# Layer-1 matmul order in the tensor queue (x product ahead of the aggregate product) and earlier window-start reads in the sync queue

A Trainium2 kernel in raw Bass, reviewed for correctness before it was run.

## The reference

~~~python
import numpy as np
import jax
import jax.numpy as jnp
def _softmax(x, axis=-1):
    return jax.nn.softmax(x, axis=axis)
def _gelu(x):
    return jax.nn.gelu(x, approximate=True)
def _silu(x):
    return jax.nn.silu(x)
def _sigmoid(x):
    return jax.nn.sigmoid(x)
def _layernorm(x, axis=-1, eps=1e-05):
    m = jnp.mean(x, axis=axis, keepdims=True)
    v = jnp.var(x, axis=axis, keepdims=True)
    return (x - m) / jnp.sqrt(v + eps)
def _scatter_add(tgt, idx, src, axis=0):
    return tgt.at[idx].add(src)
def _segment_sum(src, seg, n):
    return jax.ops.segment_sum(src, seg, n)
kernel_name = 'mk_gnn_resnorm_d1_gnn_r64_1c26e5'
def setup_inputs(seed: int=0):
    np.random.seed(seed)
    _w = jnp.asarray
    def _rec_inputs():
        import jax
        import jax.numpy as jnp
        _gk = jax.random.key(seed)
        x = -0.0005121 + 1.001 * jax.random.normal(jax.random.fold_in(_gk, 1), (50000, 64), jnp.float32)
        src = jax.random.randint(jax.random.fold_in(_gk, 2), (25000,), 0, 50000, jnp.int32)
        dst = jax.random.randint(jax.random.fold_in(_gk, 3), (25000,), 0, 50000, jnp.int32)
        _o = jnp.argsort(dst, stable=True)
        src = src[_o]
        dst = dst[_o]
        edge_attr_64 = -9.77346e-05 + 0.999888 * jax.random.normal(jax.random.fold_in(_gk, 12), (25000, 64), jnp.float32)
        return (x, src, dst, edge_attr_64)
    x, src, dst, edge_attr_64 = _rec_inputs()
    def _L0_gnn_setup():
        import jax, jax.numpy as jnp
        import numpy as np
        N_NODES = 50000
        key = jax.random.key(seed)
        ks = jax.random.split(key, 8)
        d = 64
        n_edges = 12500
        h = 256
        in_dim = 3 * d
        return {'node_feat': jax.random.normal(ks[0], (N_NODES, d), dtype=jnp.float32), 'edge_feat': jax.random.normal(ks[1], (n_edges, d), dtype=jnp.float32), 'senders': jax.random.randint(ks[2], (n_edges,), 0, N_NODES, dtype=jnp.int32), 'receivers': jax.random.randint(ks[3], (n_edges,), 0, N_NODES, dtype=jnp.int32), 'W1': jax.random.normal(ks[4], (in_dim, h), dtype=jnp.float32) * (1.0 / np.sqrt(in_dim)), 'b1': jnp.zeros((h,), dtype=jnp.float32), 'W2': jax.random.normal(ks[5], (h, d), dtype=jnp.float32) * (1.0 / np.sqrt(h)), 'b2': jnp.zeros((d,), dtype=jnp.float32)}
    _L0_gnn_all = _L0_gnn_setup()
    _L0_gnn_in = {k: v for k, v in _L0_gnn_all.items() if k in ('W1', 'b1', 'W2', 'b2')}
    del _L0_gnn_all
    return {'x': x, 'src': src, 'dst': dst, 'edge_attr_64': edge_attr_64, 'L0_gnn_W1': _L0_gnn_in['W1'], 'L0_gnn_b1': _L0_gnn_in['b1'], 'L0_gnn_W2': _L0_gnn_in['W2'], 'L0_gnn_b2': _L0_gnn_in['b2']}
def reference(x, src, dst, edge_attr_64, L0_gnn_W1, L0_gnn_b1, L0_gnn_W2, L0_gnn_b2):
    import jax
    import jax.numpy as jnp
    def _L0_gnn_ref(node_feat, edge_feat, senders, receivers, W1, b1, W2, b2):
        import jax, jax.numpy as jnp
        import numpy as np
        N_NODES = 50000
        in_agg = jax.ops.segment_sum(edge_feat, receivers, num_segments=N_NODES)
        out_agg = jax.ops.segment_sum(edge_feat, senders, num_segments=N_NODES)
        upd_in = jnp.concatenate([in_agg, out_agg, node_feat], axis=1)
        hcat = jax.nn.relu(upd_in @ W1 + b1)
        return hcat @ W2 + b2
    x = _layernorm(x + _L0_gnn_ref(x, edge_attr_64, src, dst, L0_gnn_W1, L0_gnn_b1, L0_gnn_W2, L0_gnn_b2), axis=-1)
    return x
_drawn_inputs = setup_inputs
def setup_inputs(seed=0):
    import zlib
    import numpy as np
    out = dict(_drawn_inputs(seed))
    spreads = {'L0_gnn_b1': (0.0, 0.1), 'L0_gnn_b2': (0.0, 0.1)}
    factors = {}
    for name, (base, spread) in spreads.items():
        noise = np.random.default_rng([zlib.crc32(name.encode()), seed]).standard_normal(out[name].shape)
        drawn = base * np.exp(spread * noise) if base else spread * noise
        out[name] = jnp.asarray(drawn.astype(out[name].dtype))
    for name, factor in factors.items():
        out[name] = (out[name] * factor).astype(out[name].dtype)
    return out
~~~

## The kernel before

This version passed the check below.

Parts that the change does not touch are left out, as marked.

~~~python
import concourse.bass as bass
from concourse import mybir
from contextlib import ExitStack
ALU = mybir.AluOpType
ACT = mybir.ActivationFunctionType
F32 = mybir.dt.float32
F16 = mybir.dt.float16
I32 = mybir.dt.int32
AX_X = mybir.AxisListType.X
P = 128
D = 64
H = 256
N_NODES = 50000
N_EDGES = 25000
MACRO = 4 * P
MACROS = 98
N_PAD = MACROS * MACRO
BINS = N_PAD // P
ET = -(-N_EDGES // P)
E_PAD = ET * P
ROW = D + 2
TRASH = N_PAD
EPS = 1e-5
STEP = 14
PAIRS = STEP // 2
STEPS = ET // STEP
HALVES = [(0, 6), (6, STEP)]
BC = BINS // 4
PART = 3 * STEP
CUTS = [0] + [STEP + c for c in range(0, ET - STEP, PART)] + [ET]
PARTS = list(zip(CUTS[:-1], CUTS[1:]))
LOAD_PARTS = len(PARTS)
BAND = 32
BANDS = P // BAND
BAND_DMAS = 4
ROOM = [(0, 2, 1), (2, 6, 2), (6, 9, 3), (9, STEPS, BANDS)]
INIT_PARTS = 7
INIT_TILES = BINS // INIT_PARTS
FULL = 1 << 17
def gnn_kernel(nc, x, x_cols, src, dst, dst_next, edge, w1, b1, w2, b2, out):
    in_rows = nc.dram_tensor("in_rows", [N_PAD + P, ROW], F32)
    out_rows = nc.dram_tensor("out_rows", [N_PAD + P, ROW], F32)
    tables = [out_rows, in_rows]
    with ExitStack() as ctx:
        def sb(name, shape, dt=F32):
            return ctx.enter_context(nc.sbuf_tensor(name, shape, dt))
        def psum(name, shape, dt=F32):
            return ctx.enter_context(nc.psum_tensor(name, shape, dt))
        def sem(name):
            return ctx.enter_context(nc.semaphore(name))
        ident = sb("ident", [P, P])
        earlier = sb("earlier", [P, P])
        iota_row = sb("iota_row", [P, P])
        w_agg = sb("w_agg", [P, H])
        w_x = sb("w_x", [P, H])
        w_2 = sb("w_2", [P, 2, D])
        b_1 = sb("b_1", [P, 2])
# ... lines 58 to 93 left out
        unfit = sb("unfit", [1, 1], I32)
        window_start = sb("window_start", [1, BINS], I32)
        edge_part = [sb(f"edge_part{n}", [P, PART * D]) for n in range(2)]
        init = sb("init", [P, INIT_TILES, ROW])
# ... lines 98 to 110 left out
        hot = [[sb(f"hot{j}{b}", [P, 4, P]) for b in range(2)] for j in range(2)]
        agg_T = [sb(f"agg_T{b}", [P, MACRO]) for b in range(2)]
        x_T = [sb(f"x_T{b}", [P, MACRO // 2]) for b in range(2)]
        hid = [sb(f"hid{b}", [P, 2, MACRO]) for b in range(2)]
        xb = [sb(f"xb{b}", [P, 4, D]) for b in range(2)]
# ... lines 116 to 122 left out
        mean = [sb(f"mean{b}", [P, 4]) for b in range(2)]
        var_d = [sb(f"var_d{b}", [P, 4]) for b in range(2)]
        std = [sb(f"std{b}", [P, 4]) for b in range(2)]
        shift = [sb(f"shift{b}", [P, 4]) for b in range(2)]
        rstd = [sb(f"rstd{b}", [P, 4]) for b in range(2)]
        y_t = [sb(f"y_t{b}", [P, 4, D]) for b in range(2)]
        ps_agg = [psum(f"ps_agg{b}", [P, MACRO]) for b in range(2)]
        ps_hid = [psum(f"ps_hid{b}", [P, 2, MACRO]) for b in range(2)]
        ps_yT = psum("ps_yT", [P, MACRO])
        ps_y = psum("ps_y", [P, 4, P])
        ps_rank = [ps_yT, ps_y[:].rearrange("p j n -> p (j n)")]
        weights_in = sem("weights_in")
        ends_in = sem("ends_in")
        edges_in = [sem(f"edges_in{n}") for n in range(LOAD_PARTS)]
        zeros_made = sem("zeros_made")
        band_zeroed = [sem(f"band_zeroed{band}") for band in range(BANDS)]
        packed_ready = sem("packed_ready")
        edges_packed = sem("edges_packed")
        in_stored = sem("in_stored")
        prep_chain = sem("prep_chain")
        triangles = sem("triangles")
        hot_made = sem("hot_made")
        ranked = sem("ranked")
        pair_counted = sem("pair_counted")
        rank_read = sem("rank_read")
        slot_chain = sem("slot_chain")
        slots_made = sem("slots_made")
        rows_hot = sem("rows_hot")
        rows_picked = sem("rows_picked")
        start_chain = sem("start_chain")
        starts_turned = sem("starts_turned")
        staged = sem("staged")
        slot_made = sem("slot_made")
        scatters_begun = sem("scatters_begun")
        scattered = [sem(f"scattered{i}") for i in range(STEP)]
        worst_ready = sem("worst_ready")
        worst_turned = sem("worst_turned")
        verdict_chain = sem("verdict_chain")
        unfit_ready = sem("unfit_ready")
        tables_ready = sem("tables_ready")
        in_rows_new = sem("in_rows_new")
        consts = sem("consts")
        init_made = sem("init_made")
        table_settled = [sem("out_settled"), sem("in_settled")]
        idx_wide_ready = [sem(f"idx_wide_ready{j}") for j in range(2)]
        idx_row_ready = [sem(f"idx_row_ready{j}") for j in range(2)]
        same_ready = [sem(f"same_ready{j}") for j in range(2)]
        dup_chain = [sem(f"dup_chain{j}") for j in range(2)]
        additions_begun = sem("additions_begun")
        sums_ready = [sem(f"sums_ready{j}") for j in range(2)]
        stage_ready = [sem(f"stage_ready{j}") for j in range(2)]
        x_in = [sem(f"x_in{b}") for b in range(2)]
        out_rows_in = [sem(f"out_rows_in{b}") for b in range(2)]
        in_rows_in = [sem(f"in_rows_in{b}") for b in range(2)]
        local_ready = sem("local_ready")
        out_hot_ready = sem("out_hot_ready")
        agg_ready = sem("agg_ready")
        agg_copied = sem("agg_copied")
        hid_crossed = sem("hid_crossed")
        hid_ready = sem("hid_ready")
        relu_done = sem("relu_done")
        yT_ready = sem("yT_ready")
        yT_copied = sem("yT_copied")
        y_ready = sem("y_ready")
        part_added = sem("part_added")
        xb_ready = sem("xb_ready")
        res_ready = sem("res_ready")
        stats_ready = sem("stats_ready")
        mv_chain = sem("mv_chain")
        mv_ready = sem("mv_ready")
        std_ready = sem("std_ready")
        rstd_ready = sem("rstd_ready")
        shift_ready = sem("shift_ready")
        y_done = sem("y_done")
        stored = [sem(f"stored{b}") for b in range(2)]
        INIT = (INIT_PARTS + 1) * 16
        HALF = MACROS // 2
        block = ctx.enter_context(nc.Block())
        @block.sync
        def _(sp):
            for k, e in enumerate((src, dst, dst_next)):
                sp.dma_start(ends_i[:, k, :], e.rearrange("(p t) -> p t", p=P)).then_inc(ends_in, 16)
            edge_parts = edge.rearrange("(p t) d -> p (t d)", p=P)
            def load_edges(n):
                lo, hi = PARTS[n]
                if n >= 2:
                    sp.wait_ge(edges_packed, n - 1)
                sp.dma_start(edge_part[n % 2][:, 0:(hi - lo) * D], edge_parts[:, lo * D:hi * D]).then_inc(edges_in[n], 16)
            load_edges(0)
            sp.wait_ge(band_zeroed[0], BAND_DMAS * 16)
            load_edges(1)
            sp.dma_start(w_agg[:], w1[0:P, :]).then_inc(weights_in, 16)
            for half in range(2):
                sp.dma_start(w_x[half * D:(half + 1) * D, :], w1[P:P + D, :]).then_inc(weights_in, 16)
            sp.dma_start(w_2[:], w2.rearrange("(c p) d -> p c d", p=P)).then_inc(weights_in, 16)
            with nc.allow_non_contiguous_dma(reason="256 values"):
                sp.dma_start(b_1[:], b1.rearrange("(c p) -> p c", p=P)).then_inc(weights_in, 16)
            sp.dma_start(b_2[:], b2.rearrange("(o d) -> o d", o=1).to_broadcast([P, D])).then_inc(weights_in, 16)
            sp.wait_ge(packed_ready, 2)
            in_parts = in_rows[0:E_PAD, :].rearrange("(p t) d -> p (t d)", p=P)
            for n, (lo, hi) in enumerate(PARTS):
                sp.wait_ge(edges_packed, n + 1)
                if n:
                    sp.wait_ge(scattered[0], (hi // STEP - 1) * 16)
                sp.dma_start(in_parts[:, lo * ROW:hi * ROW], packed_rows[:, lo * ROW:hi * ROW]).then_inc(in_stored, 16)
                if n + 2 < LOAD_PARTS:
                    load_edges(n + 2)
            sp.wait_ge(in_stored, LOAD_PARTS * 16)
            sp.wait_ge(unfit_ready, 1)
            with sp.If(sp.value_load(unfit[0:1, 0:1], min_val=0, max_val=1) > 0):
                sp.wait_ge(tables_ready, 1)
                sp.sem_inc(in_rows_new, 1)
            def load_in_rows(k, b):
                m = k * 2 + b
                starts = nc.values_load_multi_w_load_instructions(window_start[0:1, bass.ds(m * 4, 4)], engines=(mybir.EngineType.SP,), min_val=0, max_val=N_PAD - P)[1]
                for j in range(4):
                    sp.dma_start(rows_t[1][b][:, j, :], in_rows[bass.ds(starts[j], P), :]).then_inc(in_rows_in[b], 16)
            def load_out_rows(k, b):
                m = k * 2 + b
                sp.dma_start(rows_t[0][b][:].rearrange("p j d -> p (j d)"), out_rows[bass.ds(m * MACRO, MACRO), :].rearrange("(p j) d -> p (j d)", p=P)).then_inc(out_rows_in[b], 16)
            def load_rows(k, b):
                m = k * 2 + b
                sp.wait_ge(agg_ready, m - 1)
                sp.wait_ge(out_hot_ready, m - 1)
                load_out_rows(k, b)
                load_in_rows(k, b)
            load_in_rows(0, 0)
            load_in_rows(0, 1)
            sp.wait_ge(tables_ready, 1)
            load_out_rows(0, 0)
            load_out_rows(0, 1)
            load_rows(1, 0)
            load_rows(1, 1)
            with sp.Fori(2, HALF) as k:
                for b in range(2):
                    load_rows(k, b)
        @block.gpsimd
        def _(pool):
            nc.gpsimd.memset(ident[:], 0.0).then_inc(init_made, 1)
            nc.gpsimd.memset(earlier[:], 1.0).then_inc(init_made, 1)
            nc.gpsimd.memset(before[:], 1.0).then_inc(init_made, 1)
            nc.gpsimd.memset(not_before[:], 1.0).then_inc(init_made, 1)
            nc.gpsimd.memset(ones[:], 1.0).then_inc(triangles, 1)
            nc.gpsimd.iota(tile_first[:], [[P, BINS]], base=0, channel_multiplier=0, allow_small_or_imprecise_dtypes=True).then_inc(triangles, 1)
            nc.gpsimd.iota(tile_first_col[:], [[BC * P, 4]], base=0, channel_multiplier=P, allow_small_or_imprecise_dtypes=True).then_inc(triangles, 1)
            nc.gpsimd.memset(row_length[:], float(ET)).then_inc(triangles, 1)
            nc.gpsimd.memset(one_col[:], 1.0).then_inc(triangles, 1)
            nc.gpsimd.iota(bin_iota[:], [[1, BINS]], base=0, channel_multiplier=0, allow_small_or_imprecise_dtypes=True).then_inc(triangles, 1)
            pool.wait_ge(init_made, 4)
            nc.gpsimd.affine_select(out=before[:], in_=before[:], compare_op=ALU.is_gt, fill=0.0, base=0, pattern=[[1, P]], channel_multiplier=-1).then_inc(triangles, 1)
            nc.gpsimd.affine_select(out=not_before[:], in_=not_before[:], compare_op=ALU.is_ge, fill=0.0, base=0, pattern=[[-1, P]], channel_multiplier=1).then_inc(triangles, 1)
            nc.gpsimd.affine_select(out=ident[:], in_=ident[:], compare_op=ALU.not_equal, fill=1.0, base=0, pattern=[[-1, P]], channel_multiplier=1).then_inc(consts, 1)
            nc.gpsimd.affine_select(out=earlier[:], in_=earlier[:], compare_op=ALU.is_gt, fill=0.0, base=0, pattern=[[-1, P]], channel_multiplier=1).then_inc(consts, 1)
            nc.gpsimd.memset(eps[:], EPS).then_inc(consts, 1)
            nc.gpsimd.memset(stage[0][:], 0.0).then_inc(consts, 1)
            nc.gpsimd.memset(stage[1][:], 0.0).then_inc(consts, 1)
            nc.gpsimd.iota(iota_row[:], [[1, P]], base=0, channel_multiplier=0, allow_small_or_imprecise_dtypes=True).then_inc(consts, 1)
            for b in range(2):
                nc.gpsimd.iota(base[b][:], [[P, 4]], base=b * MACRO, channel_multiplier=0, allow_small_or_imprecise_dtypes=True).then_inc(consts, 1)
            nc.gpsimd.iota(trash_row[:], [[0, 1]], base=TRASH, channel_multiplier=1, allow_small_or_imprecise_dtypes=True).then_inc(consts, 1)
            def scatter(u, i):
                t = u * STEP + i
                pool.wait_ge(staged, t + 1)
                pool.wait_ge(slot_made, t + 1)
                pool.sem_inc(scatters_begun, 1)
                nc.gpsimd.indirect_dma_start(
                    out=out_rows[:, :], out_offset=bass.IndirectOffsetOnAxis(ap=slot[i][:], axis=0),
                    in_=staged_rows[i][:], in_offset=None, bounds_check=N_PAD - 1, oob_is_err=False).then_inc(scattered[i], 16)
            for first, end, bands in ROOM:
                for band in range(bands):
                    pool.wait_ge(band_zeroed[band], BAND_DMAS * 16)
                with pool.Fori(first, end) as u:
                    for i in range(STEP):
                        scatter(u, i)
            for i in range(STEP):
                pool.wait_ge(scattered[i], 16 * STEPS)
            pool.wait_ge(in_stored, LOAD_PARTS * 16)
            def add_all():
                nc.gpsimd.memset(init[:], 0.0).then_inc(init_made, 1)
                pool.wait_ge(init_made, 5)
                nc.gpsimd.iota(init[:, :, D:D + 1], [[0, INIT_TILES]], base=0, channel_multiplier=1, allow_small_or_imprecise_dtypes=True).then_inc(init_made, 1)
                nc.gpsimd.iota(window_start[:], [[P, BINS]], base=0, channel_multiplier=0).then_inc(init_made, 1)
                for q in range(INIT_PARTS):
                    lo = q * INIT_TILES * P
                    if q:
                        for j in range(2):
                            pool.wait_ge(table_settled[j], 16 * q)
                    nc.gpsimd.iota(init[:, :, D + 1:D + 2], [[P, INIT_TILES]], base=lo, channel_multiplier=1, allow_small_or_imprecise_dtypes=True).then_inc(init_made, 1)
                    pool.wait_ge(init_made, 8 + q)
                    rows = slice(lo, lo + INIT_TILES * P)
                    pool.dma_start(tables[0][rows, :].rearrange("(m p j) d -> p m (j d)", p=P, j=4), init[:].rearrange("p (m j) d -> p m (j d)", j=4)).then_inc(table_settled[0], 16)
                    pool.dma_start(tables[1][rows, :].rearrange("(c p) d -> p c d", p=P), init[:]).then_inc(table_settled[1], 16)
                for j in range(2):
                    pool.dma_start(tables[j][TRASH:TRASH + P, :], init[:, 0, :]).then_inc(table_settled[j], 16)
                with pool.Fori(0, ET) as t:
                    for j in range(2):
# ... lines 319 to 322 left out
                        nc.gpsimd.indirect_dma_start(
                            out=tables[j][:, :], out_offset=bass.IndirectOffsetOnAxis(ap=row_index[j][:], axis=0),
                            in_=stage[j][:], in_offset=None, compute_op=ALU.add).then_inc(table_settled[j], 16)
                for j in range(2):
                    pool.wait_ge(table_settled[j], INIT + 16 * ET)
            pool.wait_ge(unfit_ready, 1)
            with pool.If(pool.value_load(unfit[0:1, 0:1], min_val=0, max_val=1) > 0):
                add_all()
            pool.sem_inc(tables_ready, 1)
            pool.wait_ge(weights_in, 6 * 16)
            def step(k, b, first=False):
                m = k * 2 + b
                pool.wait_ge(x_in[b], k * 32 + 32)
                if not first:
                    pool.wait_ge(res_ready, m - 1)
# ... lines 338 to 344 left out
        def _(dve):
# ... lines 346 to 363 left out
            AHEAD = 3
            def bin_hots(u, q, first=False):
                if not first:
                    dve.wait_ge(pair_counted, (u - 1) * PAIRS + q + 1)
                for i in (2 * q, 2 * q + 1):
                    t = u * STEP + i
                    nc.vector.tensor_scalar(bin_hot[i][:], bin_iota[:], bins[:, bass.ds(t, 1)], None, ALU.is_equal).then_inc(hot_made, 1)
            def read_ranks(u, q, first=False):
                for i in (2 * q, 2 * q + 1):
                    t = u * STEP + i
# ... lines 374 to 378 left out
                    nc.vector.tensor_tensor_reduce(out=bin_junk[i % 4][:], in0=ps_rank[i % 2][:, 0:BINS], in1=bin_hot[i][:], scale=1.0, scalar=0.0, op0=ALU.mult, op1=ALU.add, accum_out=rank[:, i:i + 1]).then_inc(rank_read, 1)
            def place(u, q, bands, first=False):
                for half, (lo, hi) in enumerate(HALVES):
                    if hi != 2 * q + 2:
                        continue
                    cols = slice(lo, hi)
                    n = u * 2 + half
                    dve.wait_ge(rank_read, u * STEP + hi)
                    if not first:
# ... lines 388 to 391 left out
                    dve.wait_ge(slot_chain, n * 2 + 2)
                    nc.vector.tensor_tensor(slots[:, bass.ds(u * STEP + lo, hi - lo)], placed[:, cols], bin_base[:, bass.ds(u * STEP + lo, hi - lo)], ALU.add).then_inc(slots_made, 1)
            for q in range(AHEAD):
                bin_hots(0, q, True)
# ... lines 396 to 419 left out
            for c in range(4):
                dve.wait_ge(rows_picked, c + 1)
                nc.vector.tensor_scalar(smaller[:, c, :], ps_hid[c // 2][0:BC, c % 2, 0:ET], tile_first_col[:, c:c + 1], None, ALU.is_lt).then_inc(start_chain, 1)
            dve.wait_ge(start_chain, 4)
            nc.vector.tensor_reduce(smaller_count[:], smaller[:], AX_X, ALU.add).then_inc(start_chain, 1)
            dve.wait_ge(start_chain, 5)
            for c in range(4):
                bank = ps_hid[c // 2][0:BC, c % 2, :]
                nc.vector.scalar_tensor_tensor(out=start_col[:, c:c + 1], in0=smaller_count[:, c:c + 1], scalar=bank[:, ET:ET + 1], in1=bank[:, ET + 1:ET + 2], op0=ALU.mult, op1=ALU.add).then_inc(start_chain, 1)
            dve.wait_ge(starts_turned, 1)
            nc.vector.tensor_copy(first_edge[0:1, 0:BINS], ps_agg[0][0:1, 0:BINS]).then_inc(verdict_chain, 1)
            dve.wait_ge(verdict_chain, 2)
            nc.vector.tensor_tensor(sizes[:], first_edge[0:1, 1:BINS + 1], first_edge[0:1, 0:BINS], ALU.subtract).then_inc(verdict_chain, 1)
            nc.vector.tensor_scalar(window_start[:], first_edge[0:1, 0:BINS], float(E_PAD - P), None, ALU.min).then_inc(verdict_chain, 1)
            dve.wait_ge(verdict_chain, 4)
            nc.vector.tensor_reduce(verdict[:, 0:1], sizes[:], AX_X, ALU.max).then_inc(verdict_chain, 1)
# ... lines 436 to 441 left out
            dve.wait_ge(worst_turned, 1)
            nc.vector.tensor_reduce(verdict[:, 1:2], ps_hid[0][0:1, 0, 0:P], AX_X, ALU.max).then_inc(verdict_chain, 1)
            dve.wait_ge(verdict_chain, 8)
            nc.vector.scalar_tensor_tensor(out=verdict[:, 2:3], in0=verdict[:, 0:1], scalar=float(-P), in1=verdict[:, 1:2], op0=ALU.add, op1=ALU.max).then_inc(verdict_chain, 1)
            dve.wait_ge(verdict_chain, 9)
            nc.vector.tensor_scalar(unfit[:], verdict[:, 2:3], 0.0, None, ALU.is_gt).then_inc(unfit_ready, 1)
            def add_all():
# ... lines 449 to 452 left out
                with dve.Fori(0, ET) as t:
                    for j in range(2):
                        nc.vector.tensor_copy(idx_wide[j][:], table_row[j][:, bass.ds(t, 1)].to_broadcast([P, P])).then_inc(idx_wide_ready[j], 1)
                    for j in range(2):
                        dve.wait_ge(idx_row_ready[j], t + 1)
                        nc.vector.tensor_scalar(same[j][:], ps_hid[j][:, 0, 0:P], idx_wide[j][:, 0:1], None, ALU.is_equal).then_inc(same_ready[j], 1)
                        dve.wait_ge(same_ready[j], t + 1)
                        nc.vector.tensor_tensor_reduce(out=junk[:], in0=same[j][:], in1=earlier[:], scale=1.0, scalar=0.0, op0=ALU.mult, op1=ALU.add, accum_out=dup[j][:, 0:1]).then_inc(dup_chain[j], 1)
# ... lines 461 to 467 left out
            dve.wait_ge(unfit_ready, 1)
            with dve.If(dve.value_load(unfit[0:1, 0:1], min_val=0, max_val=1) > 0):
                add_all()
            dve.wait_ge(consts, 9)
            def in_hots(k, b, first=False):
                m = k * 2 + b
                dve.wait_ge(in_rows_in[b], k * 64 + 64)
# ... lines 475 to 486 left out
            def agg_copy(k, b):
                m = k * 2 + b
                dve.wait_ge(agg_ready, m + 1)
                nc.vector.tensor_copy(agg_T[b][:], ps_agg[b][:]).then_inc(agg_copied, 1)
            def norm(k, b, first=False):
                m = k * 2 + b
                dve.wait_ge(y_ready, m + 1)
# ... lines 494 to 510 left out
                nc.vector.tensor_tensor(var_d[b][:], both[b][:, :, 1], apart_sq[b][:], ALU.add).then_inc(mv_ready, 1)
            def scales(k, b, first=False):
                m = k * 2 + b
                dve.wait_ge(std_ready, m + 1)
# ... lines 515 to 551 left out
        def _(act):
            act.wait_ge(zeros_made, 1)
            slots_of = out_rows[0:N_PAD, :].rearrange("(m s) d -> m (s d)", s=MACRO)
            def clear(band):
                for q in range(BAND_DMAS):
# ... lines 557 to 560 left out
            act.wait_ge(packed_ready, 2)
            def stage_rows(u, i, first=False):
                t = u * STEP + i
                if not first:
                    act.wait_ge(scattered[i], u * 16)
                nc.scalar.copy(staged_rows[i][:], packed[:, bass.ds(t, 1), :].rearrange("p o d -> p (o d)")).then_inc(staged, 1)
                act.wait_ge(slots_made, u * 2 + (1 if i < HALVES[0][1] else 2))
                nc.scalar.copy(slot[i][:], slots[:, bass.ds(t, 1)]).then_inc(slot_made, 1)
            for n, (lo, hi) in enumerate(PARTS):
                if 0 < n < BANDS:
# ... lines 571 to 581 left out
            def add_all():
                with act.Fori(0, ET) as t:
                    for j in range(2):
                        act.wait_ge(sums_ready[j], t + 1)
                        act.wait_ge(table_settled[j], t * 16 + INIT)
                        nc.scalar.copy(stage[j][:, 0:D], ps_hid[j][:, 1, 0:D]).then_inc(stage_ready[j], 1)
            act.wait_ge(unfit_ready, 1)
            with act.If(act.value_load(unfit[0:1, 0:1], min_val=0, max_val=1) > 0):
                add_all()
            act.wait_ge(consts, 9)
            act.wait_ge(weights_in, 6 * 16)
            def load_x(k, b, first=False):
                m = k * 2 + b
                if not first:
                    act.wait_ge(hid_ready, m - 1)
                    act.wait_ge(xb_ready, m - 1)
                act.dma_start(x_T[b][:], x_cols[:, bass.ds(m * (MACRO // 2), MACRO // 2)]).then_inc(x_in[b], 16)
                act.dma_start(x_t[b][:].rearrange("p j d -> p (j d)"), x[bass.ds(m * MACRO, MACRO), :].rearrange("(p j) d -> p (j d)", p=P)).then_inc(x_in[b], 16)
            def relu(k, b):
                m = k * 2 + b
                act.wait_ge(hid_ready, m + 1)
                for c in range(2):
                    last = nc.scalar.activation(hid[b][:, c, :], ps_hid[b][:, c, :], ACT.Relu, bias=b_1[:, c:c + 1])
                last.then_inc(relu_done, 1)
            def stds(k, b):
                m = k * 2 + b
                act.wait_ge(mv_ready, m + 1)
                nc.scalar.activation(std[b][:], var_d[b][:], ACT.Sqrt, bias=eps[:], scale=1.0 / D).then_inc(std_ready, 1)
            def finish(k, b, first=False):
                m = k * 2 + b
                act.wait_ge(shift_ready, m + 1)
# ... lines 613 to 617 left out
            def store(k, b):
                m = k * 2 + b
                act.wait_ge(y_done, m + 1)
                act.dma_start(out[bass.ds(m * MACRO, MACRO), :].rearrange("(p j) d -> p (j d)", p=P), y_t[b][:].rearrange("p j d -> p (j d)")).then_inc(stored[b], 16)
            def y_copy(k, b):
                m = k * 2 + b
# ... lines 624 to 668 left out
            for b in range(2):
                act.wait_ge(stored[b], 16 * HALF)
        @block.tensor
        def _(pe):
            def count(bank, lhsT, rhs, start=False):
                return nc.tensor.matmul(bank, lhsT, rhs, start=start, stop=True, skip_group_check=True)
            def rank_pair(u, q, first=False):
                even, odd = 2 * q, 2 * q + 1
                t = u * STEP + even
                pe.wait_ge(hot_made, t + 2)
                count(ps_rank[0][:, 0:BINS], before[:], bin_hot[even][:], first).then_inc(ranked, 1)
                count(ps_rank[1][:, 0:BINS], ones[:], bin_hot[even][:], first)
                count(ps_rank[1][:, 0:BINS], before[:], bin_hot[odd][:]).then_inc(ranked, 1)
                pe.wait_ge(rank_read, t + 1)
                count(ps_rank[0][:, 0:BINS], not_before[:], bin_hot[even][:])
                count(ps_rank[0][:, 0:BINS], ones[:], bin_hot[odd][:])
                pe.wait_ge(rank_read, t + 2)
                count(ps_rank[1][:, 0:BINS], not_before[:], bin_hot[odd][:]).then_inc(pair_counted, 1)
            pe.wait_ge(triangles, 8)
            pe.wait_ge(consts, 9)
            for q in range(PAIRS):
                rank_pair(0, q, q == 0)
            with pe.Fori(1, STEPS) as u:
                for q in range(PAIRS):
                    rank_pair(u, q)
            pe.wait_ge(rows_hot, 2)
            for c in range(4):
                bank = ps_hid[c // 2][0:BC, c % 2, :]
                tiles = slice(c * BC, (c + 1) * BC)
                nc.tensor.matmul(bank[:, 0:ET], row_hot[:, tiles], ends[:, 1, :], start=True, stop=True)
                nc.tensor.matmul(bank[:, ET:ET + 1], row_hot[:, tiles], one_col[:], start=True, stop=True)
                nc.tensor.matmul(bank[:, ET + 1:ET + 2], next_below[:, tiles], row_length[:], start=True, stop=True).then_inc(rows_picked, 1)
            pe.wait_ge(start_chain, 9)
            for c in range(4):
                last = nc.tensor.matmul(ps_agg[0][0:1, c * BC:(c + 1) * BC], start_col[:, c:c + 1], ident[0:BC, 0:BC], start=True, stop=True)
            last.then_inc(starts_turned, 1)
            pe.wait_ge(worst_ready, 1)
            nc.tensor.transpose(ps_hid[0][:, 0, 0:P], worst_wide[:], ident[:]).then_inc(worst_turned, 1)
            def add_all():
                pe.wait_ge(edges_packed, LOAD_PARTS)
                with pe.Fori(0, ET) as t:
                    for j in range(2):
                        pe.wait_ge(idx_wide_ready[j], t + 1)
                        nc.tensor.transpose(ps_hid[j][:, 0, 0:P], idx_wide[j][:], ident[:]).then_inc(idx_row_ready[j], 1)
                    for j in range(2):
                        pe.wait_ge(same_ready[j], t + 1)
                        nc.tensor.matmul(ps_hid[j][:, 1, 0:D], same[j][:], packed[:, bass.ds(t, 1), 0:D].rearrange("p o d -> p (o d)"), start=True, stop=True).then_inc(sums_ready[j], 1)
                    for j in range(2):
                        pe.wait_ge(stage_ready[j], t + 1)
            pe.wait_ge(unfit_ready, 1)
            with pe.If(pe.value_load(unfit[0:1, 0:1], min_val=0, max_val=1) > 0):
                add_all()
            pe.wait_ge(weights_in, 6 * 16)
            def gather(k, b, first=False):
                m = k * 2 + b
                pe.wait_ge(out_hot_ready, m + 1)
                if not first:
                    pe.wait_ge(agg_copied, m - 1)
                for j in range(4):
                    for side in range(2):
                        half = slice(D, P) if side == 0 else slice(0, D)
                        mm = nc.tensor.matmul(ps_agg[b][half, j * P:(j + 1) * P], rows_t[side][b][:, j, 0:D], hot[side][b][:, j, :], start=True, stop=True)
                mm.then_inc(agg_ready, 1)
            def agg_part(b, c):
                nc.tensor.matmul(ps_hid[b][:, c, :], w_agg[:, c * P:(c + 1) * P], agg_T[b][:], start=True, stop=False)
            def x_part(b, c, half, stop):
                rows = slice(half * D, (half + 1) * D)
                tiles = ps_hid[b][:, c, half * (MACRO // 2):(half + 1) * (MACRO // 2)]
                return nc.tensor.matmul(tiles, w_x[rows, c * P:(c + 1) * P], x_T[b][rows], start=False, stop=stop)
            def layer1_start(k, b):
                m = k * 2 + b
                pe.wait_ge(agg_copied, m + 1)
                pe.wait_ge(x_in[b], k * 32 + 32)
                agg_part(b, 0)
                agg_part(b, 1)
                x_part(b, 0, 0, False)
                x_part(b, 1, 1, False).then_inc(hid_crossed, 1)
            def layer1_end(k, b):
                m = k * 2 + b
                pe.wait_ge(hid_crossed, m + 1)
                x_part(b, 1, 0, True)
                x_part(b, 0, 1, True).then_inc(hid_ready, 1)
            def layer2(k, b, first=False):
                m = k * 2 + b
                pe.wait_ge(relu_done, m + 1)
                if not first:
                    pe.wait_ge(yT_copied, m)
                for c in range(2):
                    mm = nc.tensor.matmul(ps_yT[c * D:(c + 1) * D, :], w_2[:, c, :], hid[b][:, c, :], start=True, stop=True)
                mm.then_inc(yT_ready, 1)
            def turn_y(k, b, first=False):
                m = k * 2 + b
                pe.wait_ge(yT_copied, m + 1)
                if not first:
                    pe.wait_ge(res_ready, m)
                by_four = y_T[b][:].rearrange("p (n j) -> p n j", j=4)
                for j in range(4):
                    mm = nc.tensor.transpose(ps_y[:, j, :], by_four[:, :, j], ident[:])
                mm.then_inc(y_ready, 1)
            gather(0, 0, True)
            gather(0, 1, True)
            layer1_start(0, 0)
            layer1_end(0, 0)
            for b in range(2):
                gather(1, b)
                layer1_start(b, 1 - b)
                layer2(0, b, b == 0)
                layer1_end(b, 1 - b)
                turn_y(0, b, b == 0)
            with pe.Fori(2, HALF) as k:
                for b in range(2):
                    gather(k, b)
                    layer1_start(k - 1 + b, 1 - b)
                    layer2(k - 1, b)
                    layer1_end(k - 1 + b, 1 - b)
                    turn_y(k - 1, b)
            layer1_start(HALF - 1, 1)
            layer2(HALF - 1, 0)
            layer1_end(HALF - 1, 1)
            turn_y(HALF - 1, 0)
            layer2(HALF - 1, 1)
            turn_y(HALF - 1, 1)
def kernel(x, src, dst, edge_attr_64, L0_gnn_W1, L0_gnn_b1, L0_gnn_W2, L0_gnn_b2):
    import numpy as np
    import concourse.bacc as bacc
    from concourse.bass_utils import run_bass_kernel_spmd
    def padded(a, rows, value):
        a = np.asarray(a)
        return np.concatenate([a, np.full((rows - a.shape[0],) + a.shape[1:], value, a.dtype)])
    x = padded(x, N_PAD, 0)
    arrays = {
        "x": x,
        "x_cols": np.ascontiguousarray(x.reshape(MACROS, 2, MACRO // 2, D).transpose(1, 3, 0, 2)).reshape(P, -1), "src": padded(src, E_PAD, N_PAD - 1), "dst": padded(dst, E_PAD, N_PAD - 1),
        "dst_next": padded(dst, E_PAD + 1, N_PAD - 1)[1:],
        "edge": padded(edge_attr_64, E_PAD, 0), "w1": np.asarray(L0_gnn_W1), "b1": np.asarray(L0_gnn_b1),
        "w2": np.asarray(L0_gnn_W2), "b2": np.asarray(L0_gnn_b2),
    }
    nc = bacc.Bacc("TRN2", target_bir_lowering=False, num_devices=1)
    args = [nc.dram_tensor(f"{n}_dram", a.shape, mybir.dt.from_np(a.dtype), kind="ExternalInput").ap() for n, a in arrays.items()]
    result = nc.dram_tensor("out_dram", (N_PAD, D), F32, kind="ExternalOutput").ap()
    gnn_kernel(nc, *args, result)
    r = run_bass_kernel_spmd(nc, [{f"{n}_dram": a for n, a in arrays.items()}], core_ids=[0])
    return r.results[0]["out_dram"][:N_NODES]
~~~

## The change

The x part of layer 1 needs only `x_T` and `w_x`, so it is moved ahead of the aggregate part and can run while the vector engine is still copying `agg_T`. `layer1_x` and `layer1_x_crossed` put the four half-bank x products into `ps_hid`, and `layer1_agg` later adds the `w_agg` product over each whole bank and signals `hid_ready`. The first two macros' x products now run before the first gather. On the sync queue, `read_starts` loads the window offsets into registers before the waits on `agg_ready` and `out_hot_ready`, which takes those loads off the path between the wait and the DMA.

~~~diff
--- before.py
+++ after.py
@@ -178,8 +178,9 @@
         out_hot_ready = sem("out_hot_ready")
         agg_ready = sem("agg_ready")
         agg_copied = sem("agg_copied")
         hid_crossed = sem("hid_crossed")
+        hid_begun = sem("hid_begun")
         hid_ready = sem("hid_ready")
         relu_done = sem("relu_done")
         yT_ready = sem("yT_ready")
         yT_copied = sem("yT_copied")
@@ -231,24 +232,26 @@
             sp.wait_ge(unfit_ready, 1)
             with sp.If(sp.value_load(unfit[0:1, 0:1], min_val=0, max_val=1) > 0):
                 sp.wait_ge(tables_ready, 1)
                 sp.sem_inc(in_rows_new, 1)
-            def load_in_rows(k, b):
-                m = k * 2 + b
-                starts = nc.values_load_multi_w_load_instructions(window_start[0:1, bass.ds(m * 4, 4)], engines=(mybir.EngineType.SP,), min_val=0, max_val=N_PAD - P)[1]
+            def read_starts(k, b):
+                m = k * 2 + b
+                return nc.values_load_multi_w_load_instructions(window_start[0:1, bass.ds(m * 4, 4)], engines=(mybir.EngineType.SP,), min_val=0, max_val=N_PAD - P)[1]
+            def load_in_rows(b, starts):
                 for j in range(4):
                     sp.dma_start(rows_t[1][b][:, j, :], in_rows[bass.ds(starts[j], P), :]).then_inc(in_rows_in[b], 16)
             def load_out_rows(k, b):
                 m = k * 2 + b
                 sp.dma_start(rows_t[0][b][:].rearrange("p j d -> p (j d)"), out_rows[bass.ds(m * MACRO, MACRO), :].rearrange("(p j) d -> p (j d)", p=P)).then_inc(out_rows_in[b], 16)
             def load_rows(k, b):
                 m = k * 2 + b
+                starts = read_starts(k, b)
                 sp.wait_ge(agg_ready, m - 1)
                 sp.wait_ge(out_hot_ready, m - 1)
                 load_out_rows(k, b)
-                load_in_rows(k, b)
-            load_in_rows(0, 0)
-            load_in_rows(0, 1)
+                load_in_rows(b, starts)
+            for b in range(2):
+                load_in_rows(b, read_starts(0, b))
             sp.wait_ge(tables_ready, 1)
             load_out_rows(0, 0)
             load_out_rows(0, 1)
             load_rows(1, 0)
@@ -728,27 +731,29 @@
                     for side in range(2):
                         half = slice(D, P) if side == 0 else slice(0, D)
                         mm = nc.tensor.matmul(ps_agg[b][half, j * P:(j + 1) * P], rows_t[side][b][:, j, 0:D], hot[side][b][:, j, :], start=True, stop=True)
                 mm.then_inc(agg_ready, 1)
-            def agg_part(b, c):
-                nc.tensor.matmul(ps_hid[b][:, c, :], w_agg[:, c * P:(c + 1) * P], agg_T[b][:], start=True, stop=False)
-            def x_part(b, c, half, stop):
+            def x_part(b, c, half):
                 rows = slice(half * D, (half + 1) * D)
                 tiles = ps_hid[b][:, c, half * (MACRO // 2):(half + 1) * (MACRO // 2)]
-                return nc.tensor.matmul(tiles, w_x[rows, c * P:(c + 1) * P], x_T[b][rows], start=False, stop=stop)
-            def layer1_start(k, b):
+                return nc.tensor.matmul(tiles, w_x[rows, c * P:(c + 1) * P], x_T[b][rows], start=True, stop=True, skip_group_check=True)
+            def layer1_x(k, b):
+                m = k * 2 + b
+                pe.wait_ge(x_in[b], k * 32 + 32)
+                x_part(b, 0, 0)
+                x_part(b, 1, 1).then_inc(hid_crossed, 1)
+            def layer1_x_crossed(k, b):
+                m = k * 2 + b
+                pe.wait_ge(hid_crossed, m + 1)
+                x_part(b, 1, 0)
+                x_part(b, 0, 1).then_inc(hid_begun, 1)
+            def layer1_agg(k, b):
                 m = k * 2 + b
                 pe.wait_ge(agg_copied, m + 1)
-                pe.wait_ge(x_in[b], k * 32 + 32)
-                agg_part(b, 0)
-                agg_part(b, 1)
-                x_part(b, 0, 0, False)
-                x_part(b, 1, 1, False).then_inc(hid_crossed, 1)
-            def layer1_end(k, b):
-                m = k * 2 + b
-                pe.wait_ge(hid_crossed, m + 1)
-                x_part(b, 1, 0, True)
-                x_part(b, 0, 1, True).then_inc(hid_ready, 1)
+                pe.wait_ge(hid_begun, m + 1)
+                for c in range(2):
+                    mm = nc.tensor.matmul(ps_hid[b][:, c, :], w_agg[:, c * P:(c + 1) * P], agg_T[b][:], start=False, stop=True, skip_group_check=True)
+                mm.then_inc(hid_ready, 1)
             def layer2(k, b, first=False):
                 m = k * 2 + b
                 pe.wait_ge(relu_done, m + 1)
                 if not first:
@@ -764,28 +769,36 @@
                 by_four = y_T[b][:].rearrange("p (n j) -> p n j", j=4)
                 for j in range(4):
                     mm = nc.tensor.transpose(ps_y[:, j, :], by_four[:, :, j], ident[:])
                 mm.then_inc(y_ready, 1)
+            for b in range(2):
+                layer1_x(0, b)
+                layer1_x_crossed(0, b)
             gather(0, 0, True)
             gather(0, 1, True)
-            layer1_start(0, 0)
-            layer1_end(0, 0)
-            for b in range(2):
-                gather(1, b)
-                layer1_start(b, 1 - b)
-                layer2(0, b, b == 0)
-                layer1_end(b, 1 - b)
-                turn_y(0, b, b == 0)
+            layer1_agg(0, 0)
+            gather(1, 0)
+            layer2(0, 0, True)
+            layer1_agg(0, 1)
+            turn_y(0, 0, True)
+            gather(1, 1)
+            layer1_x(1, 0)
+            layer2(0, 1)
+            layer1_x_crossed(1, 0)
+            layer1_agg(1, 0)
+            turn_y(0, 1)
             with pe.Fori(2, HALF) as k:
                 for b in range(2):
                     gather(k, b)
-                    layer1_start(k - 1 + b, 1 - b)
+                    layer1_x(k - 1 + b, 1 - b)
                     layer2(k - 1, b)
-                    layer1_end(k - 1 + b, 1 - b)
+                    layer1_x_crossed(k - 1 + b, 1 - b)
+                    layer1_agg(k - 1 + b, 1 - b)
                     turn_y(k - 1, b)
-            layer1_start(HALF - 1, 1)
+            layer1_x(HALF - 1, 1)
             layer2(HALF - 1, 0)
-            layer1_end(HALF - 1, 1)
+            layer1_x_crossed(HALF - 1, 1)
+            layer1_agg(HALF - 1, 1)
             turn_y(HALF - 1, 0)
             layer2(HALF - 1, 1)
             turn_y(HALF - 1, 1)
 def kernel(x, src, dst, edge_attr_64, L0_gnn_W1, L0_gnn_b1, L0_gnn_W2, L0_gnn_b2):
~~~

## The check

The check is the build for the chip, then a run in the instruction-level simulator with its race detector on. The run must end, and the outputs must be finite and agree with the reference within bounds. The ways it can end:

A. it passes
B. a data race: two accesses to the same memory (SBUF, PSUM or DRAM) that nothing orders, a PSUM bank conflict among them
C. a semaphore race: a wait that different increments can meet, or an increment or clear that is not ordered with a wait and can change what the wait sees
D. deadlock or hang: instructions wait on each other for ever, whether the build finds the cycle, the simulator stops, or the run times out
E. NaN or inf turns up in an output or on the way
F. wrong values: finite, but they differ from the reference by more than the check allows
G. a read of memory that was never written or still holds another tile's data, or an access out of bounds
H. the build refuses the kernel: no space, an operand or instruction that the hardware rules do not allow, or a check of the builder such as low-precision accumulation
I. the chip stops the program with an error

## The review, before the run

**PSUM accumulation in `ps_hid` (highest risk).** `ps_hid[b][:, c, :]` is 512 fp32 columns per partition, exactly one 2 KiB bank. Each bank now takes three matmuls: two x products of 256 columns each, then one aggregate product over all 512.

Before, the full-width `agg_part` went first with `start=True`, and both x halves added with `start=False`. Now every `x_part` carries `start=True, stop=True, skip_group_check=True`, and the aggregate carries `start=False`.

The Trainium skill's PSUM page says a start matmul clears the written bits of the whole 2 KiB bank, on every quadrant it writes. It does so whichever columns it outputs, and it leaves the data alone. A matmul without start adds where the bit is set and overwrites where it is clear. Each x product writes 128 partitions, so all four quadrants are cleared.

Trace for bank c=0:
- `x_part(b, 0, 0)` writes columns 0–255 and sets their bits.
- `x_part(b, 0, 1)` starts again. It clears the bits of all 512 columns, writes 256–511 and sets only those.
- The aggregate adds on 256–511 but overwrites 0–255, so the x product there is lost.

Trace for bank c=1:
- `x_part(b, 1, 1)` goes first and `x_part(b, 1, 0)` second.
- Columns 256–511 lose their x product.

So every node loses the x term in 128 of its 256 hidden units, in all 98 macros. With `W1` scaled by 1/sqrt(192), the lost term has standard deviation about sqrt(64/192) = 0.58 per hidden unit. After relu and `W2`, that moves outputs by a few tenths before a layernorm of order one. The result stays finite and is far outside rounding.

`skip_group_check=True` silences the group check on these matmuls. `count` in `rank_pair` uses the same flag, but passes start only on a bank's first matmul. A safe form here would start only the first x product in each bank.

**WAR on `ps_hid`.** In the loop, `layer1_x(k - 1 + b, 1 - b)` reuses the buffer of macro m-2. The `relu_done` wait in the preceding `layer2` covers that macro: for k=2, b=0 the buffer last held m=1, and `layer2(0, 1)` waited for 2. Safe.

**First use of `ps_hid`, now before the gathers.** The earlier vector reads are covered by `pe.wait_ge(start_chain, 9)` and `pe.wait_ge(unfit_ready, 1)`. The fallback path ends each trip on `stage_ready`. Safe.

**Row tiles.** x products from partitions 0–63 and 64–127 hit different banks before `hid_crossed` and the swapped banks after it. `hid_begun` precedes the aggregate. Safe.

**Counts.** `hid_crossed`, `hid_begun` and `hid_ready` each rise once per macro. The x products before the first gather raise the first two to 2, and later waits are m+1. Safe. There are roughly 100 semaphores, under the 256 on the core, of which some are reserved.

**`x_T` reuse.** `load_x` waits on `hid_ready` m-1. The signal now sits on the last aggregate, later than the x reads. Safe.

**`agg_T` reuse.** `gather(m)` follows `layer1_agg(m-2)` in PE order, and `agg_copy` waits on `agg_ready`. Safe.

**Deadlock.** PE now needs `x_in[1]` before the first gather. The `first` form of `load_x` has no PE wait, though its call sites are not shown. The `agg_copied` wait only moves later. Small risk.

**Sync queue.** `window_start` is final after `unfit_ready`, or after `tables_ready` on the fallback path. Reading it before `agg_ready` is therefore safe. DMA counts on `in_rows_in` and `out_rows_in` are unchanged.

**Reads of unwritten memory.** Both halves of each bank are written before relu reads them. Safe.

Least trusted: `start=True` on all four `x_part` calls, ahead of the `start=False` aggregate.

A 8%, B 2%, C 1%, D 2%, E 1%, F 83%, G 1%, H 2%, I 0%.

Forecast: F.

## The result

The version gave wrong values.

~~~text
output 0 (50000, 64): relative error 2.354e-01 (under 2e-2 is asked for); farthest at (27980, 34): -0.294522225856781 for -1.6992342472076416
~~~

## The repair

A later version passed the same check. Against the failing version:

~~~diff
--- before.py
+++ after.py
@@ -726,32 +726,32 @@
                 m = k * 2 + b
                 pe.wait_ge(out_hot_ready, m + 1)
                 if not first:
                     pe.wait_ge(agg_copied, m - 1)
                 for j in range(4):
                     for side in range(2):
                         half = slice(D, P) if side == 0 else slice(0, D)
                         mm = nc.tensor.matmul(ps_agg[b][half, j * P:(j + 1) * P], rows_t[side][b][:, j, 0:D], hot[side][b][:, j, :], start=True, stop=True)
                 mm.then_inc(agg_ready, 1)
-            def x_part(b, c, half):
+            def x_part(b, c, half, start):
                 rows = slice(half * D, (half + 1) * D)
                 tiles = ps_hid[b][:, c, half * (MACRO // 2):(half + 1) * (MACRO // 2)]
-                return nc.tensor.matmul(tiles, w_x[rows, c * P:(c + 1) * P], x_T[b][rows], start=True, stop=True, skip_group_check=True)
+                return nc.tensor.matmul(tiles, w_x[rows, c * P:(c + 1) * P], x_T[b][rows], start=start, stop=True, skip_group_check=True)
             def layer1_x(k, b):
                 m = k * 2 + b
                 pe.wait_ge(x_in[b], k * 32 + 32)
-                x_part(b, 0, 0)
-                x_part(b, 1, 1).then_inc(hid_crossed, 1)
+                x_part(b, 0, 0, True)
+                x_part(b, 1, 1, True).then_inc(hid_crossed, 1)
             def layer1_x_crossed(k, b):
                 m = k * 2 + b
                 pe.wait_ge(hid_crossed, m + 1)
-                x_part(b, 1, 0)
-                x_part(b, 0, 1).then_inc(hid_begun, 1)
+                x_part(b, 1, 0, False)
+                x_part(b, 0, 1, False).then_inc(hid_begun, 1)
             def layer1_agg(k, b):
                 m = k * 2 + b
                 pe.wait_ge(agg_copied, m + 1)
                 pe.wait_ge(hid_begun, m + 1)
                 for c in range(2):
                     mm = nc.tensor.matmul(ps_hid[b][:, c, :], w_agg[:, c * P:(c + 1) * P], agg_T[b][:], start=False, stop=True, skip_group_check=True)
                 mm.then_inc(hid_ready, 1)
             def layer2(k, b, first=False):
                 m = k * 2 + b
@@ -772,39 +772,39 @@
                 mm.then_inc(y_ready, 1)
             for b in range(2):
                 layer1_x(0, b)
                 layer1_x_crossed(0, b)
             gather(0, 0, True)
             gather(0, 1, True)
             layer1_agg(0, 0)
             gather(1, 0)
             layer2(0, 0, True)
+            turn_y(0, 0, True)
             layer1_agg(0, 1)
-            turn_y(0, 0, True)
             gather(1, 1)
             layer1_x(1, 0)
             layer2(0, 1)
             layer1_x_crossed(1, 0)
+            turn_y(0, 1)
             layer1_agg(1, 0)
-            turn_y(0, 1)
             with pe.Fori(2, HALF) as k:
                 for b in range(2):
                     gather(k, b)
                     layer1_x(k - 1 + b, 1 - b)
                     layer2(k - 1, b)
                     layer1_x_crossed(k - 1 + b, 1 - b)
+                    turn_y(k - 1, b)
                     layer1_agg(k - 1 + b, 1 - b)
-                    turn_y(k - 1, b)
             layer1_x(HALF - 1, 1)
             layer2(HALF - 1, 0)
             layer1_x_crossed(HALF - 1, 1)
+            turn_y(HALF - 1, 0)
             layer1_agg(HALF - 1, 1)
-            turn_y(HALF - 1, 0)
             layer2(HALF - 1, 1)
             turn_y(HALF - 1, 1)
 def kernel(x, src, dst, edge_attr_64, L0_gnn_W1, L0_gnn_b1, L0_gnn_W2, L0_gnn_b2):
     import numpy as np
     import concourse.bacc as bacc
     from concourse.bass_utils import run_bass_kernel_spmd
     def padded(a, rows, value):
         a = np.asarray(a)
         return np.concatenate([a, np.full((rows - a.shape[0],) + a.shape[1:], value, a.dtype)])
~~~

## Which parts matter

Each of these was run through the same check:

- only the part of the repair at lines 781 to 782 (from `layer1_agg(0, 1)`) of the failing version: gave wrong values, as before
- only the part of the repair at lines 787 to 788 (from `layer1_agg(1, 0)`) of the failing version: gave wrong values, as before
- only the part of the repair at lines 795 to 801 (from `layer1_agg(k - 1 + b, 1 - b)`) of the failing version: gave wrong values, as before
- the repair without its part at lines 781 to 782 (from `layer1_agg(0, 1)`) of the failing version: passed the check
- the repair without its part at lines 787 to 788 (from `layer1_agg(1, 0)`) of the failing version: passed the check
- the repair without its part at lines 795 to 801 (from `layer1_agg(k - 1 + b, 1 - b)`) of the failing version: passed the check

## Why

**The fault.** `x_part` in the failing version issues every x product with `start=True, stop=True, skip_group_check=True`. Two of these products go to each bank of `ps_hid`, and `layer1_agg` then adds over the whole bank with `start=False`. One `ps_hid[b][:, c, :]` is 512 fp32 columns, which is one 2 KiB bank. Each x product covers only 256 of those columns.

A start matmul clears the written bits of the whole bank in every quadrant it writes, and leaves the data outside its own output. A matmul without start adds where the bit is set and overwrites where it is clear (the Trainium skill's PSUM page). Each x product writes all 128 partitions, so all four quadrants are cleared.

Order of events for one macro:
- Bank c=0: `x_part(b, 0, 0)` sets columns 0–255. Then `x_part(b, 0, 1)` clears all 512 bits and sets only 256–511. The aggregate overwrites 0–255 and adds on 256–511.
- Bank c=1: `x_part(b, 1, 1)` goes first and `x_part(b, 1, 0)` second. The aggregate therefore overwrites 256–511 and adds on 0–255.

Columns are nodes of the macro and `c` selects 128 hidden units. Every node thus loses its x product in half of its 256 hidden units: units 0–127 for the first 256 nodes of a macro, units 128–255 for the rest.

The farthest element fits this. Row 27980 is column 332 of macro 54 (54 × 512 = 27648), so it lost the x product in units 128–255. It fits only weakly, since every row is hit in one half or the other.

Nothing becomes inf or NaN, because the overwrite stores a finite aggregate product. That leaves a value error, reported as a relative error of 2.354e-01 where under 2e-2 is asked for.

**What removes it.** The new `start` argument of `x_part`, with `True` for the two calls in `layer1_x` and `False` for the two in `layer1_x_crossed`. Each bank now gets one start, from its first x product. The crossed product finds its columns' bits clear, overwrites and sets them. The aggregate then finds all 512 bits set and adds everywhere. `hid_crossed` and `hid_begun` keep that order.

This cures the arithmetic and does not merely silence a check. `skip_group_check=True` stays in both versions.

**What has nothing to do with it.** The repair also moves `turn_y` ahead of `layer1_agg` in the prologue, the loop and the tail. Each of the three parts run alone (lines 781 to 782, 787 to 788, 795 to 801) still gave wrong values. The repair without any one of them passed. Moving `turn_y` changes no operand of layer 1.

**What is not settled.** The flag lines alone, with none of the three moves, were not run. The whole repair without the flag lines was not run either. The runs show that no single move cures the fault and that no single one is needed. That the flags alone suffice follows from the bit rule and the code.

## On a chip

Yes: it would give wrong numbers there too, with no error raised. The Trainium skill's PSUM page reports as measured on trn2 that a second start in the same bank and quadrant makes the first group's next matmul overwrite its partial sum.

## The review in hindsight

The forecast and the cause were right. The deciding step was to trace the written bits bank by bank through three matmuls: "The aggregate adds on 256–511 but overwrites 0–255, so the x product there is lost." It rested on two facts in the code: one `ps_hid[b][:, c, :]` is exactly one bank, and `x_part` hard-coded `start=True` for both halves of it.

The comparison with `count` in `rank_pair`, which passes start only on a bank's first matmul, pointed to the safe form. The form it named, a start on only the first x product in each bank, is the one the repair uses.

The size estimate, outputs moved by a few tenths before the layernorm, is of the same order as the reported relative error of 2.354e-01, which is taken after the layernorm. What the group check would have said without `skip_group_check=True` was not run.

## What to carry to other kernels

When an accumulation is reordered so that several narrow matmuls come before a wide one, list the matmuls of each bank in issue order and mark which columns have their written bit set after each. A start clears the bits of the whole 2 KiB bank in the quadrants it writes, not only of the columns it outputs. For each round of sums, check in every bank and quadrant that the first matmul there carries a start (or, on trn2, that the region was memset to 0.0 first and no matmul carries one), that no later one does while earlier columns of that bank and quadrant are still to be added to, and that this order is kept. Treat every `skip_group_check=True` as a place to do this trace by hand.
